# Two attention layers with LSTM, routed heads, RNN and mixture of experts

A Trainium2 kernel in Tile, and a series of changes to it. Each change is traced through the code, then its result is given.

The kernel runs a first attention layer with an LSTM and routed heads, a second attention layer, and at the end `rnn_moe`, a 512-step recurrence with routed experts. In `rnn_moe` each pass of the step loop traces one `rnn_step` and then calls `consume()`, while the generators `rnn_project`, `chunk`, `rank`, `tiles` and `collect` are resumed one yield at a time through `advance`. TensorE, ScalarE and VectorE keep the traced order under `manual_schedule`; evacuations of PSUM queued with `later` are traced by the next `consume()`. Sixteen steps fill one `ring`, eight chunks make a block of 128 steps, and each block is routed to at most 31 expert tiles through the DRAM tiles `xs` and `ys`. Waits between engines and DMAs come from the recorded reads and writes of each tile, and PSUM tags such as `pd` and `gu` have two slots each.

## The inputs

The reference program's inputs, by name, type and shape:

~~~text
x: float32 [8, 512, 256]
cond_1024: float32 [8, 256]
L0_cond_weight: float32 [1, 256, 256, 1]
L0_attn_adj_rows: int32 [32768]
L0_attn_adj_cols: int32 [32768]
L0_attn_adj_vals: float32 [32768]
L0_attn_wq: float32 [256, 64]
L0_attn_wk: float32 [256, 64]
L0_attn_wv_w: float32 [256, 256]
L0_attn_wv_b: float32 [256]
L0_attn_qkv_w: float32 [256, 1536]
L0_attn_out_w: float32 [512, 256]
L0_attn_out_b: float32 [256]
L0_attn_conv_w: float32 [8, 1, 33, 1]
L0_cond2_Wx: float32 [256, 1024]
L0_cond2_Wh: float32 [256, 1024]
L0_cond2_b: float32 [1024]
L0_ffn_Wq: float32 [256, 1024]
L0_ffn_bq: float32 [1024]
L0_ffn_Wk: float32 [256, 1024]
L0_ffn_bk: float32 [1024]
L0_ffn_Wv: float32 [256, 1024]
L0_ffn_bv: float32 [1024]
L0_ffn_Wr: float32 [256, 16]
L0_ffn_br: float32 [16]
L0_ffn_Wo: float32 [256, 256]
L0_ffn_bo: float32 [256]
L1_cond_base_up: float32 [256, 256]
L1_cond_base_down: float32 [256, 256]
L1_cond_ln_gamma: float32 [256]
L1_cond_ln_beta: float32 [256]
L1_cond_W1: float32 [256, 256]
L1_cond_bias1: float32 [256]
L1_cond_W2: float32 [256, 8192]
L1_cond_bias2: float32 [8192]
L1_attn_norm_weight: float32 [256]
L1_attn_w_qkv: float32 [3072, 256]
L1_attn_w_out: float32 [256, 1024]
L1_attn_persist_mem: float32 [16, 4, 64]
L1_cond2_Wx: float32 [256, 256]
L1_cond2_Wh: float32 [256, 256]
L1_cond2_b: float32 [256]
L1_ffn_gate_w: float32 [256, 16]
L1_ffn_gate_b: float32 [16]
L1_ffn_shared_wg: float32 [256, 128]
L1_ffn_shared_wu: float32 [256, 128]
L1_ffn_shared_wd: float32 [128, 256]
L1_ffn_experts_wg: float32 [16, 256, 128]
L1_ffn_experts_wu: float32 [16, 256, 128]
L1_ffn_experts_wd: float32 [16, 128, 256]
~~~

## The kernel

This version passes the check below. Parts that the changes do not touch are left out, as marked.

~~~python
from contextlib import ExitStack
import numpy as np
import concourse.bass as bass
import concourse.tile as tile
from concourse import mybir
from concourse.masks import make_causal_mask, make_identity
F32 = mybir.dt.float32
I32 = mybir.dt.int32
U32 = mybir.dt.uint32
AF = mybir.ActivationFunctionType
ALU = mybir.AluOpType
AX = mybir.AxisListType
PSUM = bass.MemoryType.PSUM
DRAM = bass.MemoryType.DRAM
P = 128
B = 8
S = 512
D = 256
E = 32768
NEG = -1.0e30
GT = 16
TB = 128
class State:
    def __init__(self, tc, inp, es):
        self.tc, self.nc, self.inp = tc, tc.nc, inp
        nc = self.nc
        c = es.enter_context(tc.tile_pool(name="const", bufs=1))
        self.ident = c.tile([P, P], F32, name="ident")
        make_identity(nc, self.ident)
        self.ones = c.tile([P, P], F32, name="ones")
        nc.vector.memset(self.ones, 1.0)
        self.cols = c.tile([P, 10], F32, name="cols")
        nc.sync.dma_start(out=self.cols, in_=inp["cols"])
        self.cond = c.tile([B, D], F32, name="cond")
        nc.sync.dma_start(out=self.cond, in_=inp["cond"])
        self.condT = c.tile([P, 2, B], F32, name="condT")
        condp = c.tile([B, D], F32, name="condp")
        nc.sync.dma_start(out=condp, in_=inp["cond_p"])
        self.h0T = c.tile([P, 2, B], F32, name="h0T")
        self.xT = c.tile([P, 2, B, S], F32, name="xT")
        with tc.tile_pool(name="c_ps", bufs=1, space=PSUM) as ps:
            pt = ps.tile([P, 2, B], F32, name="pt")
# ... lines 43 to 45 left out
            ph = ps.tile([P, 2, B], F32, name="ph")
# ... lines 47 to 49 left out
    def pool(self, es, name, bufs=1, space=None):
        if space is None:
            return es.enter_context(self.tc.tile_pool(name=name, bufs=bufs))
        return es.enter_context(self.tc.tile_pool(name=name, bufs=bufs, space=space))
def bcast_rows(ap, parts, dims, offset=0):
    return bass.AP(ap.tensor, ap.offset + offset, [[0, parts]] + [list(d) for d in dims])
def load_kp(nc, pool, src, name, n, k=2, eng=None):
    t = pool.tile([P, k, n], F32, name=name)
    (eng or nc.sync).dma_start(out=t, in_=src.rearrange("(k p) n -> p k n", p=P))
    return t
def nystrom(K, dr, denseT, xgT):
# ... lines 61 to 63 left out
    H, PR, M = 8, 4, 64
    with ExitStack() as es:
# ... lines 66 to 76 left out
        toep = npool.tile([P, H, 160], F32, name="toep")
        skew = dr.tile([P * 2297], F32, name="skew")
# ... lines 79 to 82 left out
        eyes = npool.tile([P, PR, M], F32, name="eyes")
# ... lines 84 to 87 left out
        eye = npool.tile([P, 3, PR, M], F32, name="eye")
        for n, f in enumerate((7.0, 15.0, 13.0)):
            nc.gpsimd.tensor_scalar(eye[:, n], eyes, f, None, ALU.mult)
        halves = npool.tile([P, 2], F32, name="halves")
# ... lines 92 to 94 left out
        mx = npool.tile([P, 2], F32, name="mx")
        nc.vector.memset(mx, 0.0)
        pooled = npool.tile([P, 2, S], F32, name="pooled")
# ... lines 98 to 104 left out
        qlT = big.tile([P, PR, S], F32, name="qlT", tag="big")
        klT = big.tile([P, PR, S], F32, name="klT", tag="big")
        for pr in range(PR):
            for dst, base, sc in ((qlT, 0, 1.0 / 64.0), (klT, 512, 1.0 / 8.0)):
                pl = ps.tile([P, S], F32, name="pl", tag="mm")
# ... lines 110 to 112 left out
        a2 = big.tile([P, PR, B, M], F32, name="a2", tag="big")
        st2 = npool.tile([P, PR, B], F32, name="st2")
        s2 = npool.tile([P, PR, B], F32, name="s2")
        cm = npool.tile([2, PR], F32, name="cm")
        for pr in range(PR):
            p2 = pp.tile([P, B, M], F32, name="p2", tag="po")
# ... lines 119 to 129 left out
            pc = pq.tile([2, S], F32, name="pc", tag="pq")
# ... lines 131 to 134 left out
        pm = pq.tile([1, 2, P], F32, name="pm", tag="pq")
        for i in range(2):
            nc.tensor.transpose(pm[:, i, :], mx[:, i : i + 1], ident)
        m12 = npool.tile([1, 2], F32, name="m12")
        nc.vector.tensor_reduce(m12, pm, AX.X, ALU.max)
        rsc = npool.tile([1, 1], F32, name="rsc")
        nc.vector.tensor_tensor(rsc, m12[:, 0:1], m12[:, 1:2], ALU.mult)
        nc.vector.reciprocal(rsc, rsc)
        pb = pq.tile([P, 1], F32, name="pb", tag="pq")
        mm(pb, ones[0:1, :], rsc, start=True, stop=True)
        rs = npool.tile([P, 1], F32, name="rs")
        nc.vector.tensor_copy(rs, pb)
        def pairs(lhs, rhs, name):
            po = pv.tile([P, PR, M], F32, name=name, tag="pv")
            for hh in range(2):
                r = slice(hh * 64, hh * 64 + 64)
                for pr in range(PR):
                    mm(po[r, pr, :], lhs[r, pr, :], rhs[r, pr, :], start=True, stop=True)
            return po
        X = npool.tile([P, PR, M], F32, name="X")
        nc.vector.tensor_copy(X, a2[:, :, 0, :])
        pX = pairs(X, eyes, "pX")
        XT = npool.tile([P, PR, M], F32, name="XT")
        nc.scalar.copy(XT, pX)
        Z = zp.tile([P, PR, M], F32, name="Z", tag="Z")
        ZT = zp.tile([P, PR, M], F32, name="ZT", tag="ZT")
        nc.vector.tensor_scalar(Z, XT, rs, None, ALU.mult)
        nc.vector.tensor_scalar(ZT, X, rs, None, ALU.mult)
        for it in range(6):
            py = pairs(XT, Z, "py")
            pyt = pairs(Z, XT, "pyt")
            T = zp.tile([P, PR, M], F32, name="T", tag="T")
            YT = zp.tile([P, PR, M], F32, name="YT", tag="YT")
            nc.vector.scalar_tensor_tensor(T, py, -1.0, eye[:, 0], ALU.mult, ALU.add)
            nc.scalar.copy(YT, pyt)
            for n in (1, 2):
                px = pairs(YT, T, "px")
                T = zp.tile([P, PR, M], F32, name="T", tag="T")
# ... lines 173 to 175 left out
            Z = zp.tile([P, PR, M], F32, name="Z", tag="Z")
            ZT = zp.tile([P, PR, M], F32, name="ZT", tag="ZT")
            nc.vector.tensor_scalar(Z, pz, 0.25, None, ALU.mult)
            nc.scalar.activation(ZT, pzt, AF.Copy, scale=0.25)
        qT = big.tile([P, PR, S], F32, name="qT", tag="big")
        kT = big.tile([P, PR, S], F32, name="kT", tag="big")
        for pr in range(PR):
            for dst, base, sc in ((kT, 512, 1.0), (qT, 0, 1.0 / 8.0)):
                pl = ps.tile([P, S], F32, name="pl2", tag="mm")
# ... lines 185 to 187 left out
        v = big.tile([P, 4, S], F32, name="v", tag="big")
        for c in range(4):
            pl = ps.tile([P, S], F32, name="pl3", tag="mm")
# ... lines 191 to 193 left out
        kv = npool.tile([P, PR, M], F32, name="kv")
        for pr in range(PR):
            p3 = ps.tile([P, S], F32, name="p3", tag="mm")
# ... lines 197 to 199 left out
            nm = sp.tile([P, 1], F32, name="nm")
            sm = sp.tile([P, 1], F32, name="sm")
            e3 = sp.tile([P, S], F32, name="e3")
# ... lines 203 to 205 left out
            pt3 = pt_.tile([P, 4, P], F32, name="pt3", tag="pt")
            for c in range(4):
                nc.tensor.transpose(pt3[:, c, :], e3[:, c * P : (c + 1) * P], ident)
            e3T = sp.tile([P, 4, P], F32, name="e3T")
            nc.vector.tensor_copy(e3T, pt3)
            pkv = pq.tile([P, M], F32, name="pkv", tag="pq")
# ... lines 212 to 216 left out
        a1T = big.tile([P, PR, S], F32, name="a1T", tag="big")
        for c in range(4):
            a1 = sp.tile([P, PR, 2, M], F32, name="a1")
            mx1 = sp.tile([P, 2, PR], F32, name="mx1")
            for hh in range(2):
                r = slice(hh * 64, hh * 64 + 64)
                p1 = ps.tile([P, PR, M], F32, name="p1", tag="mm")
# ... lines 224 to 228 left out
            sm1 = sp.tile([P, H], F32, name="sm1")
# ... lines 230 to 233 left out
            pt1 = pt_.tile([P, PR, P], F32, name="pt1", tag="pt")
# ... lines 235 to 238 left out
        W2 = npool.tile([P, PR, M], F32, name="W2")
        nc.vector.tensor_copy(W2, pw)
        oT = big.tile([P, PR, S], F32, name="oT", tag="big")
        for pr in range(PR):
            po = pp.tile([P, S], F32, name="po", tag="po")
# ... lines 244 to 252 left out
        for dc in range(2):
            pg = ps.tile([P, S], F32, name="pg", tag="mm")
# ... lines 255 to 257 left out
def modulated(K, denseT):
# ... lines 259 to 261 left out
    with ExitStack() as es:
# ... lines 263 to 269 left out
        for b in range(B):
            t = ep.tile([P, 2, 512], F32, name="et", tag="et")
# ... lines 272 to 275 left out
        eps = tp.tile([B, 1], F32, name="eps")
        nc.vector.memset(eps, 1e-8)
        ysT = tp.tile([P, 2, B], F32, name="ysT")
        nc.vector.tensor_scalar(ysT, K.condT, 1.0 / 16.0, None, ALU.mult)
        ys2 = tp.tile([P, 2, B], F32, name="ys2")
        nc.vector.tensor_tensor(ys2, ysT, ysT, ALU.mult)
        sqw = tp.tile([P, 2, D], F32, name="sqw")
        nc.vector.tensor_tensor(sqw, wT, wT, ALU.mult)
        pss = pq.tile([B, D], F32, name="pss", tag="pq")
        for k in range(2):
            mm(pss, ys2[:, k, :], sqw[:, k, :], start=(k == 0), stop=(k == 1))
        rdn = tp.tile([B, D], F32, name="rdn")
        nc.scalar.activation(rdn, pss, AF.Sqrt, bias=eps)
        nc.vector.reciprocal(rdn, rdn)
        sel = tp.tile([B, B, P], F32, name="sel")
        nc.vector.tensor_copy(sel, ident[0:B, 0:B].unsqueeze(2).to_broadcast([B, B, P]))
        for b in range(B):
            pn = pq.tile([P, D], F32, name="pn", tag="pq")
            mm(pn, sel[:, b, :], rdn, start=True, stop=True)
            wn = sp.tile([P, 2, D], F32, name="wn", tag="wn")
            for k in range(2):
                nc.vector.scalar_tensor_tensor(wn[:, k, :], wT[:, k, :], ysT[:, k, b : b + 1], pn, ALU.mult, ALU.mult)
            for dc in range(2):
                pd = ps.tile([P, 2, D], F32, name="pd", tag="mm")
# ... lines 300 to 304 left out
        for b in range(B):
            for dc in range(2):
                pt = ps.tile([P, 2, 2, P], F32, name="pt", tag="mm")
# ... lines 308 to 312 left out
def edge_sums(K, enc0, ps, pq, dr, alpha):
    nc, inp = K.nc, K.inp
    mm = nc.tensor.matmul
    NE = E // P
    with ExitStack() as es:
        xp = K.pool(es, "x")
        sp = K.pool(es, "x_s", 3)
        rows = xp.tile([P, NE], I32, name="rows")
        colsi = xp.tile([P, NE], I32, name="colsi")
        vals = xp.tile([P, NE], F32, name="vals")
# ... lines 323 to 326 left out
        half = xp.tile([P, NE], I32, name="half")
        rhi = xp.tile([P, NE], F32, name="rhi")
        rlo = xp.tile([P, NE], F32, name="rlo")
# ... lines 330 to 333 left out
        iota = xp.tile([P, 32], F32, name="iota")
        nc.gpsimd.iota(iota, [[1, 32]], base=0, channel_multiplier=0, allow_small_or_imprecise_dtypes=True)
        rf = xp.tile([P, NE], F32, name="rf")
        cf = xp.tile([P, NE], F32, name="cf")
        cn = xp.tile([P, NE], F32, name="cn")
        idx = xp.tile([P, NE], I32, name="idx")
# ... lines 340 to 346 left out
        gath = xp.tile([P, NE], F32, name="gath")
        q0 = xp.tile([64, S], F32, name="q0")
        k0 = xp.tile([64, S], F32, name="k0")
        for dst, w, sc in ((q0, wq, 1.0 / 8.0), (k0, wk, 1.0)):
            pl = ps.tile([64, S], F32, name="pl4", tag="mm")
# ... lines 352 to 354 left out
        sdr = dr.tile([S * S, 1], F32, name="sdr")
        sc0 = xp.tile([P, 4, S], F32, name="sc0")
        for c in range(4):
            pl = ps.tile([P, S], F32, name="pl5", tag="mm")
# ... lines 359 to 371 left out
        pA = pq.tile([32, 16], F32, name="pA", tag="pA")
        GR = 16
        for g in range(NE // GR):
            gs = slice(g * GR, (g + 1) * GR)
            ohh = sp.tile([P, GR, 32], F32, name="ohh")
            ohl = sp.tile([P, GR, 16], F32, name="ohl")
            nc.vector.tensor_tensor(ohh, rhi[:, gs].unsqueeze(2).to_broadcast([P, GR, 32]), iota.unsqueeze(1).to_broadcast([P, GR, 32]), ALU.is_equal)
            nc.vector.tensor_tensor(ohl, rlo[:, gs].unsqueeze(2).to_broadcast([P, GR, 16]), iota[:, 0:16].unsqueeze(1).to_broadcast([P, GR, 16]), ALU.is_equal)
            con = sp.tile([P, GR], F32, name="con")
# ... lines 381 to 385 left out
        A32 = xp.tile([32, 16], F32, name="A32")
        nc.vector.tensor_copy(A32, pA)
        wide = xp.tile([32, 32, 16], F32, name="wide")
# ... lines 389 to 391 left out
        pr = ps.tile([P, S], F32, name="pr", tag="mm")
        mm(pr, K.ones[0:32, :], wide.rearrange("p h l -> p (h l)"), start=True, stop=True)
        nmA = xp.tile([P, 1], F32, name="nmA")
        smA = xp.tile([P, 1], F32, name="smA")
# ... lines 396 to 399 left out
def l0_attention(K, es, states):
# ... lines 401 to 404 left out
    denseT = dp.tile([P, 2, B, S], F32, name="denseT")
    xgT = dp.tile([P, 2, S], F32, name="xgT")
    alpha = dp.tile([P, S], F32, name="alpha")
    wvw = dp.tile([P, 2, D], F32, name="wvw")
    nc.sync.dma_start(out=wvw, in_=inp["wv_w"].rearrange("(k p) n -> p k n", p=P))
    def gating(gp, pp):
        TT, STT = nc.vector.tensor_tensor, nc.vector.scalar_tensor_tensor
        for t in range(0, S, GT):
            ts = slice(t, t + GT)
            d, x = denseT[:, :, :, ts], xT[:, :, :, ts]
            e, v, sg = [gp.tile([P, 2, B, GT], F32, name=n, tag=n) for n in ("e", "v", "sg")]
            pv = pp.tile([P, 2, B * GT], F32, name="pv", tag="pv")
# ... lines 417 to 439 left out
    with ExitStack() as e1:
# ... lines 441 to 445 left out
        with ExitStack() as e2:
# ... lines 447 to 449 left out
            enc0 = wp.tile([P, 2, S], F32, name="enc0")
# ... lines 451 to 463 left out
def lstm_weights(K, wp):
# ... lines 465 to 467 left out
    bias = wp.tile([P, 1024], F32, name="bias")
# ... lines 469 to 477 left out
def lstm(K, hT, rest, weights, extra):
# ... lines 479 to 481 left out
    STT = nc.vector.scalar_tensor_tensor
    XB = GT
    RB = 8
    with ExitStack() as es:
# ... lines 486 to 492 left out
        h0 = wp.tile([P, 2, B], F32, name="h0")
        nc.vector.tensor_scalar(h0, K.h0T, 2.0, None, ALU.mult)
        pick = ident.rearrange("p (b t) -> p t b", b=B)
        pga = [psg.tile([P, 3, 64], F32, name=f"pga{i}") for i in range(2)]
        pgo = [psg.tile([P, 64], F32, name=f"pgo{i}") for i in range(2)]
        for t in (*pga, *pgo):
            nc.vector.memset(t, 0.0)
        X = sp.tile([P, 4, 2, B], F32, name="X", tag="X")
        nc.vector.memset(X[:, 3], 0.0)
        def project(t0):
            xw = xp.tile([P, 1024], F32, name="xw", tag="xw")
            px = psx.tile([P, 1024], F32, name="px", tag="px")
            xc = xp.tile([P, 2, P], F32, name="xc", tag="xc")
# ... lines 506 to 516 left out
        def seed(t, xw):
            tt = t % XB
            for j in range(4):
                mm(pga[t % 2][32 * j : 32 * j + B], pick[:, tt, :], xw[:, j * 256 : j * 256 + 192], start=True, stop=False)
            for j in range(4):
                mm(pgo[t % 2][32 * j : 32 * j + B], pick[:, tt, :], xw[:, j * 256 + 192 : j * 256 + 256], start=True, stop=False)
# ... lines 523 to 530 left out
        E = mybir.EngineType
        es.enter_context(K.tc.manual_schedule(engines={E.PE, E.Activation, E.DVE}))
        for t in range(S):
            if t % RB == 0:
                last = ring
                ring = rp.tile([P, RB, 2, B], F32, name="ring", tag="ring")
# ... lines 537 to 546 left out
            G = sp.tile([P, 4, 2, 32], F32, name="G", tag="G")
# ... lines 548 to 550 left out
            to = sp.tile([P, 2, B], F32, name="to", tag="to")
            nc.scalar.activation(to, G[:, 3, :, 0:B], AF.Tanh)
            pr = sp.tile([P, 2, 2, B], F32, name="pr", tag="pr")
            STT(pr, X[:, 0:2], 1.0, X[:, 2:4], ALU.add, ALU.mult)
            X = sp.tile([P, 4, 2, B], F32, name="X", tag="X")
            STT(X[:, 3], pr[:, 1], 0.5, pr[:, 0], ALU.mult, ALU.add)
            th = sp.tile([P, 2, B], F32, name="th", tag="th")
# ... lines 558 to 573 left out
def routed_heads(K, hT, T):
# ... lines 575 to 577 left out
    NH, NA = 16, 4
    with ExitStack() as es:
# ... lines 580 to 590 left out
        br = wp.tile([B, NH], F32, name="br")
        nc.sync.dma_start(out=br, in_=inp["moh_br"].partition_broadcast(B))
        hsum = wp.tile([P, 2, B], F32, name="hsum")
        nc.vector.tensor_reduce(hsum, hT, AX.X, ALU.add)
        pl = pj.tile([B, NH], F32, name="pl", tag="pj")
        for k in range(2):
            mm(pl, hsum[:, k, :], wr[:, k, :], start=(k == 0), stop=(k == 1))
        lg = wp.tile([B, NH], F32, name="lg")
        nc.vector.scalar_tensor_tensor(lg, pl, 1.0 / S, br, ALU.mult, ALU.add)
        nm = wp.tile([B, 1], F32, name="nm")
        sm = wp.tile([B, 1], F32, name="sm")
# ... lines 602 to 605 left out
        top = wp.tile([B, 8], F32, name="top")
        topi = wp.tile([B, 8], U32, name="topi")
        nc.vector.max(out=top, in_=lg)
        nc.vector.max_index(out=topi, in_max=top, in_values=lg)
        gi = wp.tile([B, 2, NA], F32, name="gi")
# ... lines 611 to 616 left out
        gd = wp.tile([B, B, 2, NA], F32, name="gd")
        for b in range(B):
            nc.vector.tensor_scalar(gd[:, b], gi, ident[0:B, b : b + 1], None, ALU.mult)
        pb = pj.tile([P, B, 2, NA], F32, name="pb", tag="pj")
        mm(pb.rearrange("p b i n -> p (b i n)"), ones[0:B, :], gd.rearrange("p b i n -> p (b i n)"), start=True, stop=True)
        gb = wp.tile([P, B, 2, NA], F32, name="gb")
        nc.vector.tensor_copy(gb, pb)
        gs = wp.tile([P, B, 2], F32, name="gs")
# ... lines 625 to 627 left out
        gq = wp.tile([P, B], F32, name="gq")
        nc.vector.scalar_tensor_tensor(gq, gs[:, :, 0], 1.0 / 8.0, gs[:, :, 0], ALU.mult, ALU.mult)
        gh = wp.tile([P, B, 2, 2], F32, name="gh")
# ... lines 631 to 634 left out
        pcol = wp.tile([P, 2], F32, name="pcol")
        nc.gpsimd.iota(pcol, [[P, 2]], base=0, channel_multiplier=1, allow_small_or_imprecise_dtypes=True)
        pmod = wp.tile([P, 2], F32, name="pmod")
# ... lines 638 to 641 left out
        wof = wp.tile([P, B, 2, NA], I32, name="wof")
        for k in range(2):
            nc.vector.tensor_scalar(wof[:, :, k, :], gb[:, :, 1, :], float(D), pcol[:, k : k + 1], ALU.mult, ALU.add)
        bof = wp.tile([P, B, 4], I32, name="bof")
        nc.vector.tensor_scalar(bof[:, :, 0], gs[:, :, 1], 64.0, pmod[:, 1:2], ALU.mult, ALU.add)
        pm32 = wp.tile([P, 1], F32, name="pm32")
# ... lines 648 to 650 left out
        W, Q, V, SM, ET, OT = {}, {}, {}, {}, {}, {}
        def gather(b):
            w = gp.tile([P, 2, NA, 192], F32, name="w", tag="w")
            bs = gp.tile([P, 4, 3], F32, name="bs", tag="bs")
# ... lines 655 to 670 left out
        def prepare(b):
            w, bs = W[b]
            wr_ = gp.tile([P, 2, 2, 2, P], F32, name="wq", tag="wq")
# ... lines 674 to 679 left out
            bg = gp.tile([P, 4], F32, name="bg", tag="bg", bufs=3)
# ... lines 681 to 683 left out
        def project(b, i):
            w, bs, wr_, bg = W[b]
            if i == 0:
                Q[b] = qp.tile([P, 2, 2, S], F32, name="qk", tag="qk")
            for h in range(2):
                pp = pj.tile([P, S], F32, name="pp", tag="pj")
                for k in range(2):
                    mm(pp, wr_[:, k, i, h], hT[:, k, b, :], start=(k == 0), stop=(k == 1))
                if i == 0:
                    nc.scalar.activation(Q[b][:, i, h, :], pp, AF.Identity, bias=bg[:, h : h + 1], scale=gq[:, b : b + 1])
                else:
                    nc.scalar.activation(Q[b][:, i, h, :], pp, AF.Identity, bias=bs[:, h, 1:2])
        def values(b):
            w = W[b][0]
            v = V[b] = qp.tile([P, 4, NA, 64], F32, name="v", tag="v")
            for cc in range(2):
                pv = pj.tile([P, 2, NA, 64], F32, name="pv", tag="pj")
                for c in range(2):
                    at = (2 * cc + c) * P
                    for k in range(2):
                        mm(pv[:, c], hT[:, k, b, at : at + P], w[:, k, :, 128:192], start=(k == 0), stop=(k == 1))
                nc.vector.tensor_copy(v[:, 2 * cc : 2 * cc + 2], pv)
        def scores(b, c):
            pe = [psc.tile([P, S], F32, name="pe", tag="pe") for _ in range(NA)]
# ... lines 708 to 711 left out
            nm = sp.tile([P, NA], F32, name="nm", tag="nm")
            su = sp.tile([P, NA], F32, name="su", tag="su")
            rc = sp.tile([P, NA], F32, name="rc", tag="rc")
            sm = SM[b, c] = [mp.tile([P, S], F32, name="sm", tag="sm") for _ in range(NA)]
# ... lines 716 to 722 left out
        def transposes(b, c):
            sm = SM.pop((b, c))
            ET[b, c] = []
            for a in range(NA):
                pt = ptr.tile([P, 4, P], F32, name="pt", tag="pt")
                for j in range(4):
                    nc.tensor.transpose(pt[:, j, :], sm[a][:, j * P : (j + 1) * P], ident)
                t = ep.tile([P, 4, P], F32, name="eT", tag="eT")
                (nc.scalar.copy if a % 2 else nc.vector.tensor_copy)(t, pt)
                ET[b, c].append(t)
        def average(b, c):
            eT, bg = ET.pop((b, c)), W[b][3]
            if c == 0:
                OT[b] = qp.tile([P, 2, S], F32, name="oT", tag="oT")
            po = pj.tile([P, 2, P], F32, name="po", tag="pj")
            for pr in range(2):
                for j in range(4):
                    for f in range(2):
                        a = 2 * pr + f
                        mm(po[64 * f : 64 * f + 64, pr, :], V[b][:, j, a, :], eT[a][:, j, :], start=(j == 0), stop=(j == 3))
            for pr in range(2):
                nc.scalar.activation(OT[b][:, pr, c * P : (c + 1) * P], po[:, pr, :], AF.Identity, bias=bg[:, 2 + pr : 3 + pr], scale=gh[:, b, 0, pr : pr + 1])
        def output(b):
            for dc in range(2):
                px = pj.tile([P, S], F32, name="px", tag="pj")
                for pr in range(2):
                    mm(px, wo[:, pr, dc * P : (dc + 1) * P], OT[b][:, pr, :], start=(pr == 0), stop=(pr == 1))
                nc.vector.scalar_tensor_tensor(xT[:, dc, b, :], px, K.cols[:, 4 + dc : 5 + dc], xT[:, dc, b, :], ALU.add, ALU.add)
# ... lines 751 to 757 left out
        for n in range(len(units) + 2):
            if n < len(units):
# ... lines 760 to 770 left out
                if n == 9:
                    T.constants(K, wp, pj.tile([64, D], F32, name="ppv", tag="pj"))
# ... lines 773 to 779 left out
class Layer1:
    def __init__(self, K, es, wd):
# ... lines 782 to 786 left out
        self.cos = wp.tile([P, S], F32, name="cos")
        self.sin = wp.tile([P, S], F32, name="sin")
        self.pmk = wp.tile([P, 4, 2, 4], F32, name="pmk")
        self.pmkd = wp.tile([P, 4, 2, 16], F32, name="pmkd")
        self.pmo = wp.tile([64, D], F32, name="pmo")
        self.mask = wp.tile([P, 4 + S], F32, name="mask")
# ... lines 793 to 796 left out
    def constants(self, K, pool, bank):
        nc = K.nc
        nc.gpsimd.memset(self.mask[:, 0 : 4 + S - P], 0.0)
        make_causal_mask(nc, self.mask[:, 4 + S - P : 4 + S], NEG)
        pmv = pool.tile([P, 8, 64], F32, name="pmv")
        nc.sync.dma_start(out=pmv, in_=K.inp["pm_v"])
        for pr in range(8):
            nc.tensor.matmul(bank, pmv[:, pr, :], self.wout[:, pr, :], start=(pr == 0), stop=(pr == 7))
        nc.vector.tensor_copy(self.pmo, bank)
def adaptive_hidden(K, hT):
    nc, inp = K.nc, K.inp
    mm = nc.tensor.matmul
    with ExitStack() as es:
# ... lines 810 to 812 left out
        gam = wp.tile([B, D], F32, name="gam")
        bet = wp.tile([B, D], F32, name="bet")
        nc.sync.dma_start(out=gam, in_=inp["ln_gamma"].partition_broadcast(B))
        nc.sync.dma_start(out=bet, in_=inp["ln_beta"].partition_broadcast(B))
        st = wp.tile([B, 2], F32, name="st")
        xm = wp.tile([B, D], F32, name="xm")
        sq = wp.tile([B, D], F32, name="sq")
        eps = wp.tile([B, 1], F32, name="eps")
# ... lines 821 to 830 left out
        cT = wp.tile([P, 2, B], F32, name="cT")
        pt = ps.tile([P, 2, B], F32, name="pt", tag="ps")
# ... lines 833 to 835 left out
        for m in range(2):
            ph = ps.tile([P, B], F32, name="ph", tag="ps")
# ... lines 838 to 840 left out
def adaptive_weights(K, wd, hT):
    nc, inp = K.nc, K.inp
    mm = nc.tensor.matmul
    with ExitStack() as es:
        sp = K.pool(es, "d_s", 2)
        ps = K.pool(es, "d_ps", 1, PSUM)
        for n in range(16):
            c = slice(n * S, (n + 1) * S)
            w2 = sp.tile([P, 2, S], F32, name="w2")
            nc.sync.dma_start(out=w2, in_=inp["ada_w2"][:, c].rearrange("(k p) n -> p k n", p=P))
            b2 = sp.tile([B, S], F32, name="b2")
            nc.sync.dma_start(out=b2, in_=inp["ada_b2"][c].partition_broadcast(B))
            pw = ps.tile([B, S], F32, name="pw", tag="ps")
# ... lines 854 to 856 left out
            ws = sp.tile([B, S], F32, name="ws")
# ... lines 858 to 860 left out
class Attention:
    def __init__(self, K, T, es):
        self.K, self.T, nc = K, T, K.nc
        yp = self.yp = K.pool(es, "t_y", 1)
        self.eps = yp.tile([P, 1], F32, name="eps")
# ... lines 866 to 879 left out
    def bank(self, shape, name):
        return self.pmm.tile(shape, F32, name=name, tag="mm")
    def adapt(self, b):
        K, T, nc, mm = self.K, self.T, self.K.nc, self.K.nc.tensor.matmul
        ab = self.hp.tile([8, 4, D], F32, name="ab", tag="ab")
        nc.sync.dma_start(out=ab, in_=T.wd[b].rearrange("(s r d) -> r s d", s=4, r=8))
        Wd = self.yp.tile([P, 2, D], F32, name="Wd")
        Wu = self.yp.tile([P, 2, D], F32, name="Wu")
# ... lines 888 to 892 left out
        mid = self.yp.tile([P, 2, S], F32, name="mid", tag="mid")
# ... lines 894 to 899 left out
    def residual(self, b):
        K, nc, mm = self.K, self.K.nc, self.K.nc.tensor.matmul
        y = self.yp.tile([P, 2, S], F32, name="y")
        for m in range(2):
            py = self.bank([P, S], "py")
            for k in range(2):
                mm(py, self.Wu[:, k, m * P : (m + 1) * P], self.mid[:, k, :], start=(k == 0), stop=(k == 1))
            nc.vector.tensor_tensor(y[:, m, :], py, K.xT[:, m, b, :], ALU.add)
        self.y = y
    def norm(self, b):
        K, nc, mm, y = self.K, self.K.nc, self.K.nc.tensor.matmul, self.y
        sq = self.yp.tile([P, 2, S], F32, name="sq", tag="mid")
# ... lines 912 to 915 left out
        rstd = self.yp.tile([P, S], F32, name="rstd")
        nc.scalar.activation(rstd, pn, AF.Sqrt, bias=self.eps, scale=1.0 / D)
        nc.vector.reciprocal(rstd, rstd)
        hn = self.hn[b] = self.hp.tile([P, 2, S], F32, name="hn", tag="hn")
        for k in range(2):
            nc.vector.scalar_tensor_tensor(hn[:, k, :], y[:, k, :], K.cols[:, 8 + k : 9 + k], rstd, ALU.mult, ALU.mult)
    def rotated(self, b, g, i):
        K, T, nc, mm = self.K, self.T, self.K.nc, self.K.nc.tensor.matmul
        off = 4 * i
        t = self.qp.tile([P, 2, off + S], F32, name="kt" if i else "qt", tag="kt" if i else "qt")
# ... lines 926 to 928 left out
        A, R = [], []
        for h in range(2):
# ... lines 931 to 933 left out
            a = self.rp.tile([P, S], F32, name="ra", tag="ra")
            r = self.rp.tile([P, S], F32, name="rr", tag="rr")
# ... lines 936 to 941 left out
    def values(self, b, g):
        T, nc, mm = self.T, self.K.nc, self.K.nc.tensor.matmul
        v = self.v[b, g] = self.vp.tile([P, 4, D], F32, name="v", tag="v")
        for cc in range(2):
            pv = self.bank([P, 2, D], "pv")
            for i in range(2):
                at = (2 * cc + i) * P
                for k in range(2):
                    mm(pv[:, i, :], self.hn[b][:, k, at : at + P], T.wqkv[:, k, 2048 + g * D : 2048 + (g + 1) * D], start=(k == 0), stop=(k == 1))
            nc.scalar.copy(v[:, 2 * cc : 2 * cc + 2, :], pv)
    def scores(self, b, g, c):
# ... lines 953 to 958 left out
        pe = [self.psc.tile([P, S], F32, name="pe", tag="pe") for _ in range(4)]
# ... lines 960 to 963 left out
        sm = [self.mp.tile([P, 4 + S], F32, name="sm", tag="sm") for _ in range(4)]
        nm = self.sp.tile([P, 4], F32, name="nm", tag="nm")
        su = self.sp.tile([P, 4], F32, name="su", tag="su")
        if lo:
# ... lines 968 to 970 left out
            first = self.sp.tile([P, 4], F32, name="first", tag="first")
# ... lines 972 to 981 left out
        rc = self.sp.tile([P, 4], F32, name="rc", tag="rc")
# ... lines 983 to 986 left out
        if g == 0:
            self.pme[b, c] = self.sp.tile([P, 16, 4], F32, name="pme", tag=f"pme{c}", bufs=2)
# ... lines 989 to 991 left out
    def transposes(self, b, g, c):
        K, nc = self.K, self.K.nc
        sm = self.sm.pop((b, g, c))
        eT = self.eT[b, g, c] = []
        for a in range(4):
            pt = self.ptr.tile([P, 4, P], F32, name="pt", tag="pt")
            for j in range(c + 1):
                nc.tensor.transpose(pt[:, j, :], sm[a][:, 4 + j * P : 4 + (j + 1) * P], K.ident)
            t = self.ep.tile([P, 4, P], F32, name="eT", tag="eT")
            (nc.scalar.copy if a == 3 else nc.vector.tensor_copy)(t[:, 0 : c + 1, :], pt[:, 0 : c + 1, :])
            eT.append(t)
    def average(self, b, g, c):
        nc, mm = self.K.nc, self.K.nc.tensor.matmul
        eT, v = self.eT.pop((b, g, c)), self.v[b, g]
        if c == 0:
            self.oT[b, g] = self.op.tile([P, 2, S], F32, name="oT", tag="oT")
        po = self.bank([P, 2, P], "po")
        for pr in range(2):
            for j in range(c + 1):
                for f in range(2):
                    a = 2 * pr + f
                    mm(po[64 * f : 64 * f + 64, pr, :], v[:, j, 64 * a : 64 * a + 64], eT[a][:, j, :], start=(j == 0), stop=(j == c))
        nc.scalar.copy(self.oT[b, g][:, :, c * P : (c + 1) * P], po)
    def output(self, b, dc):
        K, T, nc, mm = self.K, self.T, self.K.nc, self.K.nc.tensor.matmul
        if dc == 0:
# ... lines 1018 to 1020 left out
            self.eM = self.yp.tile([64, S], F32, name="eM")
# ... lines 1022 to 1029 left out
def l1_attention(K, T):
    with ExitStack() as es:
        A = Attention(K, T, es)
# ... lines 1033 to 1064 left out
XB = 16
NB = S // TB
def chunk_x(K, M, n, tag):
    xc = M.hp.tile([P, 2, P], F32, name=tag, tag=tag)
    for k in range(2):
        K.nc.gpsimd.tensor_copy(xc[:, k].rearrange("p (b t) -> p b t", b=B), K.xT[:, k, :, n * XB : (n + 1) * XB])
    return xc
def rnn_project(K, M):
    for n in range(1, S // XB):
        xc = chunk_x(K, M, n, "xp")
        yield 0
        px = M.psx.tile([P, D], F32, name="px", tag="px")
        for k in range(2):
            K.nc.tensor.matmul(px, xc[:, k], M.wx[:, k, :], start=(k == 0), stop=(k == 1))
            if k == 1:
                M.later(lambda n=n, px=px: K.nc.vector.tensor_tensor(M.xw[:, n, :], px, M.rbias, ALU.add))
            yield 1
def rnn_seed(K, M, t):
    pick = K.ident.rearrange("p (b t) -> p t b", b=B)
    for j in range(4):
        K.nc.tensor.matmul(
            M.pg[t % 2][32 * j : 32 * j + B], pick[:, t % XB, :], M.xw[:, t // XB, 64 * j : 64 * j + 64], start=True, stop=False
        )
def rnn_step(K, M, t):
    nc, mm = K.nc, K.nc.tensor.matmul
    at = t % XB
    if at == 0:
        M.last, M.ring = M.ring, M.rg.tile([P, XB, 2, 32], F32, name="ring", tag="ring")
# ... lines 1093 to 1099 left out
    h = M.hp.tile([P, 64], F32, name="h", tag="h")
    nc.scalar.activation(h, pg, AF.Tanh)
    nc.vector.transpose(M.ring[:, at].rearrange("p k b -> p (k b)"), h)
class Experts:
    NE = 16
    def __init__(self, K, M, nb):
        self.K, self.M, self.nb = K, M, nb
        self.xs, self.ys = M.xs[nb % 2], M.ys[nb % 2]
        self.hr, self.acc = [], []
        self.top, self.topi = self.rp("top", [8, 8]), self.rp("topi", [8, 8], U32)
    def rp(self, name, shape, dt=F32):
        return self.M.rp.tile([P] + shape, dt, name=name, tag=name)
    def chunk(self, c, ring):
        K, M, NE = self.K, self.M, self.NE
        nc, mm, later = K.nc, K.nc.tensor.matmul, M.later
        t0 = self.nb * TB + c * XB
        hT = M.hp.tile([P, 2, B, XB], F32, name="hT", tag="hT")
        for k in range(2):
            nc.gpsimd.tensor_copy(hT[:, k], ring[:, :, k, 0:B].rearrange("p t b -> p b t"))
        xc = chunk_x(K, M, t0 // XB, "xc")
        hk = [hT[:, k].rearrange("p b t -> p (b t)") for k in range(2)]
        yield 0
        yield 0
        po = M.pd.tile([P, D + NE], F32, name="po", tag="pd")
        pr, pt = po[:, D:], po[:, 0:D].rearrange("p (k t) -> p k t", k=2)
        for k in range(2):
            mm(pr, hk[k], M.wr[:, k, :], start=(k == 0), stop=(k == 1))
        for k in range(2):
            nc.tensor.transpose(pt[:, k, :], hk[k], K.ident)
        hr = M.ap.tile([P, D], F32, name="hr", tag="hr", bufs=18)
        self.hr.append(hr)
        rl = M.sp.tile([P, NE], F32, name="rl", tag="rl")
        def logits():
            nc.vector.tensor_tensor(rl, pr, M.rb, ALU.add)
            nc.scalar.activation(rl, rl, AF.Sigmoid)
            nc.scalar.copy(hr, po[:, 0:D])
        later(logits)
        pw = M.pgu.tile([P, 2, P], F32, name="pw", tag="gu")
        mm(pw[:, 0], M.wg[:, 0, :], hk[0], start=True, stop=False)
        yield 1
        mm(pw[:, 0], M.wg[:, 1, :], hk[1], start=False, stop=True)
        for k in range(2):
            mm(pw[:, 1], M.wu[:, k, :], hk[k], start=(k == 0), stop=(k == 1))
        a = M.sp.tile([P, P], F32, name="a", tag="a")
        def act():
            nc.scalar.activation(a, pw[:, 0], AF.Sigmoid)
            nc.vector.max(out=self.top[:, c, :], in_=rl)
            nc.vector.max_index(out=self.topi[:, c, :], in_max=self.top[:, c, :], in_values=rl)
            nc.vector.tensor_tensor(a, pw[:, 0], a, ALU.mult)
        later(act)
        yield 1
        later(lambda: nc.vector.tensor_tensor(a, pw[:, 1], a, ALU.mult))
        yield 0
        yield 0
        pd = M.pd.tile([P, D], F32, name="pd", tag="pd")
        mm(pd, a, M.wd, start=True, stop=False)
        yield 1
        pj = pd.rearrange("p (j k r) -> p k j r", j=4, k=2)
        for k in range(2):
            mm(pj[:, k], xc[:, k], K.ident, start=False, stop=(k == 1))
        acc = M.ap.tile([P, D], F32, name="acc", tag="acc", bufs=22)
        self.acc.append(acc)
        later(
            lambda: nc.vector.tensor_tensor(
                acc.rearrange("p (j k r) -> p j k r", j=4, k=2),
                pd.rearrange("p (j k r) -> p j k r", j=4, k=2),
                hr.rearrange("p (k j r) -> p j k r", j=4, k=2),
                ALU.add,
            )
        )
        yield 1
    def rank(self):
        K, M, NE, NT, rp, top = self.K, self.M, self.NE, self.M.NT, self.rp, self.top
        nc, mm, C = K.nc, K.nc.tensor.matmul, TB // XB
        ti = rp("ti", [C, 2])
        nc.vector.tensor_copy(ti, self.topi[:, :, 0:2])
# ... lines 1176 to 1196 left out
        pk = M.psx.tile([P, C + 1, NE], F32, name="pk", tag="px")
        mm(pk[:, 0:C, :].rearrange("p c e -> p (c e)"), M.before, both.rearrange("p c e -> p (c e)"), start=True, stop=False)
        mm(pk[:, 0:C, :].rearrange("p c e -> p (c e)"), K.ones, run[:, 0:C, :].rearrange("p c e -> p (c e)"), start=False, stop=True)
        mm(pk[:, C, :], K.ones, run[:, C, :], start=True, stop=True)
        yield 0
        ni, nt, end, base = rp("ni", [NE], I32), rp("nt", [NE]), rp("end", [NE]), rp("base", [NE])
        nc.vector.tensor_scalar(ni, pk[:, C, :], 127.0, None, ALU.add)
        nc.vector.tensor_scalar(ni, ni, 7, None, ALU.arith_shift_right)
        nc.vector.tensor_copy(nt, ni)
# ... lines 1206 to 1210 left out
        rk = rp("rk", [C, NE])
        nc.vector.tensor_tensor(rk, pk[:, 0:C, :], base.unsqueeze(1).to_broadcast([P, C, NE]), ALU.add)
        self.row, rf = rp("row", [C, 2], I32), rp("rf", [C, 2])
        for i in range(2):
# ... lines 1215 to 1231 left out
        le = M.rp.tile([P, NT, NE], F32, name="le", tag="le", bufs=1)
        nc.vector.tensor_tensor(le, end.unsqueeze(1).to_broadcast([P, NT, NE]), M.tile.unsqueeze(2).to_broadcast([P, NT, NE]), ALU.is_le)
        yield 0
        ex = rp("ex", [NT])
        nc.vector.tensor_reduce(ex, le, AX.X, ALU.add)
        yield 0
        nc.vector.tensor_scalar(ex, ex, float(NE - 1), float(P), ALU.min, ALU.mult)
        self.wrow = rp("wrow", [NT], I32)
        nc.vector.tensor_scalar(self.wrow, ex, M.pcol, None, ALU.add)
        rs = rp("rs", [C])
# ... lines 1242 to 1247 left out
    def tiles(self):
        K, M, NT = self.K, self.M, self.M.NT
        nc, mm, later = K.nc, K.nc.tensor.matmul, M.later
        W, X, G, A, T = {}, {}, {}, {}, {}
        def fetch(m):
            W[m] = M.wp.tile([P, 768], F32, name="w", tag="w")
            nc.gpsimd.indirect_dma_start(
                out=W[m], out_offset=None, in_=M.experts, in_offset=bass.IndirectOffsetOnAxis(ap=self.wrow[:, m : m + 1], axis=0)
            )
            X[m] = M.sp.tile([P, D], F32, name="x", tag="x")
            nc.sync.dma_start(out=X[m], in_=self.xs[m * P : (m + 1) * P, :])
        def turn(m, k):
            if k == 0:
                T[m] = M.pxt.tile([P, 2, P], F32, name="pt", tag="xt"), M.sp.tile([P, 2, P], F32, name="xT", tag="xT")
            pt, xT = T[m]
            nc.tensor.transpose(pt[:, k, :], X[m][:, k * P : (k + 1) * P], K.ident)
            later(lambda: nc.scalar.copy(xT[:, k, :], pt[:, k, :]))
            if k == 1:
                T.pop(m)
                X[m] = xT
        def gate(m, k):
            if k == 0:
                G[m] = M.pgu.tile([P, 2, P], F32, name="pg", tag="gu")
            mm(G[m].rearrange("p g i -> p (g i)"), X[m][:, k, :], W[m][:, k * D : (k + 1) * D], start=(k == 0), stop=(k == 1))
            if k == 1:
                X.pop(m)
                later(lambda: act(m, G.pop(m)))
        def act(m, pg):
            a = A[m] = M.sp.tile([P, P], F32, name="ea", tag="ea")
            nc.scalar.activation(a, pg[:, 0, :], AF.Sigmoid)
            nc.vector.tensor_tensor(a, pg[:, 0, :], a, ALU.mult)
            nc.vector.tensor_tensor(a, pg[:, 1, :], a, ALU.mult)
        def back(m):
            pa = M.pd.tile([P, P], F32, name="pa", tag="pd")
            nc.tensor.transpose(pa, A.pop(m), K.ident)
            aT = A[m] = M.sp.tile([P, P], F32, name="aT", tag="aT")
            later(lambda: nc.vector.tensor_copy(aT, pa))
        def down(m):
            py = M.pd.tile([P, D], F32, name="py", tag="pd")
            mm(py, A.pop(m), W.pop(m)[:, 2 * D : 3 * D], start=True, stop=True)
            def keep():
                y = M.sp.tile([P, D], F32, name="y", tag="y")
                nc.scalar.copy(y, py)
                nc.sync.dma_start(out=self.ys[m * P : (m + 1) * P, :], in_=y)
            later(keep)
        for m in range(3):
            fetch(m)
        yield 1
# ... lines 1296 to 1298 left out
        for m in range(NT + 2):
            for n in range(3):
                if n < 2 and m < NT:
                    gate(m, n)
                    if m + 1 < NT:
                        turn(m + 1, n)
                    yield 1
                if n == 2:
                    if 0 <= m - 2 < NT:
                        down(m - 2)
                    if 0 <= m - 1 < NT:
                        back(m - 1)
                    if m + 3 < NT:
                        fetch(m + 3)
                    yield 1
    def collect(self):
        K, M, nc = self.K, self.M, self.K.nc
        C, Y = TB // XB, {}
        for c in range(C + 2):
            if c < C:
                for i in range(2):
                    y = Y[c, i] = M.sp.tile([P, D], F32, name="yg", tag="yg", bufs=6)
# ... lines 1321 to 1333 left out
def rnn_moe(K, out):
    nc, inp = K.nc, K.inp
    with ExitStack() as es:
        wp = K.pool(es, "m_w")
        M = Scope()
        M.NT = (2 * B * TB + 16 * (P - 1)) // P
        dr = K.pool(es, "m_dram", 1, DRAM)
        M.xs = [dr.tile([M.NT * P, D], F32, name=f"xs{i}") for i in range(2)]
        M.ys = [dr.tile([M.NT * P, D], F32, name=f"ys{i}") for i in range(2)]
        zero = wp.tile([P, D], F32, name="zero")
# ... lines 1344 to 1351 left out
        M.rbias = wp.tile([P, D], F32, name="rbias")
        nc.sync.dma_start(out=M.rbias, in_=inp["rnn_b"].partition_broadcast(P))
        M.wr = load_kp(nc, wp, inp["gate_w"], "wr", 16)
        M.rb = wp.tile([P, 16], F32, name="rb")
# ... lines 1356 to 1358 left out
        M.wd = wp.tile([P, D], F32, name="wd")
        nc.sync.dma_start(out=M.wd, in_=inp["shared_wd"])
        M.iota = wp.tile([P, 16], F32, name="iota")
        M.tile = wp.tile([P, M.NT], F32, name="tile")
        M.pcol = wp.tile([P, 1], F32, name="pcol")
        col = wp.tile([P, P], F32, name="col")
        for t, n, m in ((M.iota, 16, 0), (M.tile, M.NT, 0), (M.pcol, 1, 1), (col, P, 0)):
            nc.gpsimd.iota(t, [[1, n]], base=0, channel_multiplier=m, allow_small_or_imprecise_dtypes=True)
        M.before = wp.tile([P, P], F32, name="before")
        nc.vector.tensor_scalar(M.before, col, M.pcol, None, ALU.is_gt)
        M.out = out
        M.xw = wp.tile([P, S // XB, D], F32, name="xw")
# ... lines 1371 to 1378 left out
        M.pg = [psg.tile([P, 64], F32, name=f"pg{i}") for i in range(2)]
        for t in M.pg:
            nc.vector.memset(t, 0.0)
        M.pxt = K.pool(es, "m_xt", 1, PSUM)
        M.pgu = K.pool(es, "m_gu", 2, PSUM)
        M.pd = K.pool(es, "m_pd", 2, PSUM)
        M.ring = None
        xc = chunk_x(K, M, 0, "xp")
        px = M.psx.tile([P, D], F32, name="px", tag="px")
        for k in range(2):
            nc.tensor.matmul(px, xc[:, k], M.wx[:, k, :], start=(k == 0), stop=(k == 1))
        nc.vector.tensor_tensor(M.xw[:, 0, :], px, M.rbias, ALU.add)
        due = []
        M.later = due.append
        rnn_seed(K, M, 0)
        E = mybir.EngineType
        def consume():
            now = due[:]
            due.clear()
            for f in now:
                f()
        def advance(queue):
            while queue:
                used = next(queue[0], None)
                if used is not None:
                    return used
                queue.pop(0)
            return 0
        big, ranks, chunks, gathers = [rnn_project(K, M)], [], [], []
        def ranked(x):
            yield from x.rank()
            for _ in range(20):
                yield 0
            big.append(tiled(x))
        def tiled(x):
            yield from x.tiles()
            gathers.append(x.collect())
        with K.tc.manual_schedule(engines={E.PE, E.Activation, E.DVE}):
            for t in range(S):
                at = t % XB
                if t % TB == 0:
                    blk = Experts(K, M, t // TB)
                rnn_step(K, M, t)
                consume()
# ... lines 1423 to 1425 left out
                if at == XB - 1:
                    chunks.append(blk.chunk(t % TB // XB, M.ring))
                    if t % TB == TB - 1:
                        def late(x=blk, ring=M.ring):
                            yield from x.chunk(TB // XB - 1, ring)
                            ranks.append(ranked(x))
                        chunks[-1] = late()
            while chunks or ranks or big or gathers:
                consume()
# ... lines 1435 to 1438 left out
NAMES = [
# ... lines 1440 to 1445 left out
def two_layers_kernel(tc, *args):
    inp, out = dict(zip(NAMES, args)), args[-1]
    with ExitStack() as es:
        K = State(tc, inp, es)
        with tc.tile_pool(name="wd", bufs=1, space=DRAM) as dp, ExitStack() as eh:
            wd = dp.tile([B, 8192], F32, name="wd")
            gT = eh.enter_context(tc.tile_pool(name="gT", bufs=1, side="right")).tile([P, 2, B], F32, name="gT")
            el = eh.enter_context(ExitStack())
            def states():
                hp = eh.enter_context(tc.tile_pool(name="hT", bufs=1, side="right"))
                lw = el.enter_context(tc.tile_pool(name="l_w", bufs=1, side="right"))
                return hp.tile([P, 2, B, S], F32, name="hT"), lw
# ... lines 1458 to 1462 left out
            with ExitStack() as e1:
                T = Layer1(K, e1, wd)
# ... lines 1465 to 1468 left out
def rope_tables():
    d = 64
    inv = np.float32(1.0) / np.power(np.float32(10000.0), np.arange(0, d, 2, dtype=np.float32) / np.float32(d))
    ang = np.tile(np.arange(S, dtype=np.float32)[None, :] * inv.astype(np.float32)[:, None], (4, 1))
    return np.cos(ang), np.sin(ang)
FEATURES = np.arange(D).reshape(4, 2, 32).transpose(1, 0, 2).reshape(D)
def lay_out(i):
    i = {k: np.asarray(v) for k, v in i.items()}
    F = FEATURES
    def two(n):
        v = i[n] if n == "L1_cond_bias1" else i[n][F]
        return v.reshape(2, P).T
    def heads(n):
        return i["L0_ffn_" + n].reshape(D, 16, 64)[F].transpose(1, 0, 2)
    def gates(w):
        w = w.reshape(w.shape[:-1] + (4, 4, 64))
        return w[..., [0, 1, 3, 2], :, :].swapaxes(-2, -3).reshape(w.shape[:-3] + (1024,))
    def rank_major(w):
        w = w.reshape(w.shape[:-1] + (4, D, 8)).swapaxes(-1, -2)
        return np.stack([w[..., n, :, F].transpose(1, 2, 0) if n % 2 == 0 and w.ndim > 3 else w[..., n, :, :][..., F] if n % 2 == 0 else w[..., n, :, :] for n in range(4)], -3).reshape(w.shape[:-3] + (-1,))
# ... lines 1489 to 1500 left out
    def rotary(w):
        r = w[:2048].reshape(2, 4, 4, 32, 2, D).transpose(0, 1, 4, 2, 3, 5).reshape(2048, D)
        return np.concatenate([r, w[2048:]], 0)
# ... lines 1504 to 1562 left out
def kernel(**inputs):
# ... lines 1564 to 1568 left out
    for name in NAMES:
        a = np.ascontiguousarray(laid[name])
        arrays[f"in_{name}_dram"] = a
        args.append(nc.dram_tensor(f"in_{name}_dram", a.shape, mybir.dt.from_np(a.dtype), kind="ExternalInput").ap())
    args.append(nc.dram_tensor("out_0_dram", (B, S, D), F32, kind="ExternalOutput").ap())
# ... lines 1574 to 1578 left out
~~~

## The check

Each version is built for the chip and then run in the instruction-level simulator with its race detector on. The run must end, and the outputs must be finite and agree with the reference within bounds. A version can fail by a data race (a PSUM bank conflict among them), a semaphore race, a deadlock, NaN or inf, wrong values, a read of memory that it has not written, or a refusal by the build. The simulator fills memory that was never written with NaN and refuses most reads of bytes that still belong to an earlier tile. Tile gives a tile its slot at its first write; tiles of one tag take their slots in the order in which the code first writes them, while other ready work may be reordered; a deadlock over slots is found when the kernel is built.

## Change 1, to the kernel above

~~~diff
--- before.py
+++ after.py
@@ -1258,13 +1258,12 @@
             nc.sync.dma_start(out=X[m], in_=self.xs[m * P : (m + 1) * P, :])
         def turn(m, k):
             if k == 0:
-                T[m] = M.pxt.tile([P, 2, P], F32, name="pt", tag="xt"), M.sp.tile([P, 2, P], F32, name="xT", tag="xT")
-            pt, xT = T[m]
-            nc.tensor.transpose(pt[:, k, :], X[m][:, k * P : (k + 1) * P], K.ident)
-            later(lambda: nc.scalar.copy(xT[:, k, :], pt[:, k, :]))
+                T[m] = M.pxt.tile([P, 2, P], F32, name="pt", tag="xt")
+            nc.tensor.transpose(T[m][:, k, :], X[m][:, k * P : (k + 1) * P], K.ident)
             if k == 1:
-                T.pop(m)
-                X[m] = xT
+                pt = T.pop(m)
+                X[m] = M.sp.tile([P, 2, P], F32, name="xT", tag="xT")
+                later(lambda: nc.scalar.copy(X[m], pt))
         def gate(m, k):
             if k == 0:
                 G[m] = M.pgu.tile([P, 2, P], F32, name="pg", tag="gu")
@@ -1407,8 +1406,6 @@
         big, ranks, chunks, gathers = [rnn_project(K, M)], [], [], []
         def ranked(x):
             yield from x.rank()
-            for _ in range(20):
-                yield 0
             big.append(tiled(x))
         def tiled(x):
             yield from x.tiles()
~~~

This change has `turn` transpose both halves into one `pt` and queue a single copy into an `xT` made at the second half, and it removes the twenty idle yields before `big.append(tiled(x))`. Two things are to be checked: whether the deferred copy finds the `xT` tile in `X[m]` and is issued before `gate(m, 0)` reads it, and whether `fetch` reads `self.xs` and `self.wrow` only after `rank` has written them.

Both transposes write halves of one `pt`. Only the call with `k == 1` stores the new `xT` in `X[m]`, after its transpose has taken the old `X[m]` as input. The queued `nc.scalar.copy(X[m], pt)` looks `X[m]` up when `consume` calls it, and `X.pop(m)` stands only in `gate(m, 1)`. `gate(0, 0)` lies one yield after `turn(0, 1)`, and every later `gate(m, 0)` two yields after `turn(m, 1)`. `consume()` runs in each pass of both loops, so the copy is traced before the gate matmuls and finds `xT`. The single `xt` slot of `M.pxt` holds too: `turn(m + 1, 0)` comes after `gate(m, 0)`, hence after the copy that reads the old `pt`.

`ranked` exhausts `x.rank()` by `yield from` before it reaches `big.append(tiled(x))`, and `fetch` runs only inside that new generator. What `rank` writes to `self.wrow` and `self.xs` is therefore traced first, and `fetch` waits on those recorded writes. The twenty yields issued no instruction and added no wait.

Verdict: it passes the check.

Result: the version passed the check.

## Change 2, on top of change 1

~~~diff
--- before.py
+++ after.py
@@ -1423,8 +1423,8 @@
                 if at == XB - 1:
                     chunks.append(blk.chunk(t % TB // XB, M.ring))
                     if t % TB == TB - 1:
-                        def late(x=blk, ring=M.ring):
-                            yield from x.chunk(TB // XB - 1, ring)
+                        def late(x=blk):
+                            yield from x.chunk(TB // XB - 1, M.ring)
                             ranks.append(ranked(x))
                         chunks[-1] = late()
             while chunks or ranks or big or gathers:
~~~

This change drops the `ring` default argument of `late`, so that the block's last chunk takes `M.ring` when the generator body first runs. Two things are to be checked: whether `M.ring` at that moment is still the tile that holds the last `XB` steps of block `x`, and whether every slice that `chunk` copies from that ring into `hT` has been written by then.

`rnn_step` replaces the ring whenever `at == 0`, by `M.last, M.ring = M.ring, M.rg.tile(`. For block 0, `chunks[-1] = late()` is the last statement of pass 127, and creating a generator runs none of its body. The body starts in pass 128 or later, and `rnn_step(K, M, t)` stands ahead of `consume()` and the lines after it in pass 128. `M.ring` read there is the tile for steps 128 to 143. The tile with steps 112 to 127 is no longer `M.ring`.

`chunk` copies `ring[:, :, k, 0:B]`, all sixteen slices, into `hT`. `rnn_step` fills one slice per step, through `M.ring[:, at]`. The preceding chunk has eight yields in sixteen passes, so `late` starts in pass 128, when only slice 0 is written. Slices 1 to 15 are written by instructions traced after the GpSimd copy, which therefore does not wait for them. Their bytes still belong to an earlier `ring`, and the read is refused. A chip would route and transform stale hidden states there.

Verdict: it reads memory that it has not written, or goes out of bounds.

Result: the version read memory that it had not written, or went out of bounds.

~~~text
RuntimeError: Attempt to read data for sbuf tensor ring_40516 (id: 5647) accessed memory that's potentially conflicting with
  - ring_39625 (line 1092, 
~~~

## Change 3, on top of change 1

~~~diff
--- before.py
+++ after.py
@@ -1406,6 +1406,8 @@
         big, ranks, chunks, gathers = [rnn_project(K, M)], [], [], []
         def ranked(x):
             yield from x.rank()
+            for _ in range(20):
+                yield 0
             big.append(tiled(x))
         def tiled(x):
             yield from x.tiles()
~~~

This change puts back the twenty idle yields between the end of `rank` and `big.append(tiled(x))`, while `turn` keeps its single copy per tile. Two things are to be checked: whether `collect` still releases the `acc` tiles before later calls of `chunk` need their slots, and whether the deferred copy in `turn` fills the `xT` held in `X[m]` before `gate(m, 0)` reads it.

Four blocks of eight chunks make 32 `acc` tiles for `bufs=22`. The 23rd belongs to the chunk appended in pass 367 and needs the first one, which `collect` of block 0 must release. That block's last chunk starts in pass 128. Of the 240 passes from 128 to 367, fifteen chunks mark 60 with `yield 1`, leaving 180. The last chunk's eight yields, the twenty idle ones and the 1 + 2·31 + 33 = 96 printed yields of `tiles` use at most 124 of them, which leaves at least 56 for `rank`, the first turns of `tiles` and the ten rounds of `collect`. `turn` contains no yield, so its single copy shifts none of these passes from those of the kernel above, which has the same twenty yields and passes the check; the slot is released in time.

`turn(0, 1)` stores `xT` in `X[0]` and queues `nc.scalar.copy(X[m], pt)`; then comes one yield, and after it `gate(0, 0)`. For other tiles two yields lie between `turn(m, 1)` and `gate(m, 0)`. `consume()` runs in every pass, so the copy is traced first. `X.pop(m)` comes only in `gate(m, 1)`, so the lookup finds `xT`, and the gate matmul waits on that write.

Verdict: it passes the check.

Result: the version passed the check.

## Change 4, to the kernel above

~~~diff
--- before.py
+++ after.py
@@ -1132,7 +1132,7 @@
         def logits():
             nc.vector.tensor_tensor(rl, pr, M.rb, ALU.add)
             nc.scalar.activation(rl, rl, AF.Sigmoid)
-            nc.scalar.copy(hr, po[:, 0:D])
+            nc.scalar.copy(hr, pt.rearrange("p k t -> p (k t)"))
         later(logits)
         pw = M.pgu.tile([P, 2, P], F32, name="pw", tag="gu")
         mm(pw[:, 0], M.wg[:, 0, :], hk[0], start=True, stop=False)
@@ -1407,8 +1407,6 @@
         big, ranks, chunks, gathers = [rnn_project(K, M)], [], [], []
         def ranked(x):
             yield from x.rank()
-            for _ in range(20):
-                yield 0
             big.append(tiled(x))
         def tiled(x):
             yield from x.tiles()
~~~

This change has `logits` copy `hr` from `pt`, flattened by `rearrange`, instead of from `po[:, 0:D]`, and removes the twenty idle yields before `big.append(tiled(x))`. Two things are to be checked: whether the flattened `pt` names the same columns of `po` in the same order, and whether `fetch` reads `self.xs` and `self.wrow` only after `rank` has written them.

`pt` is `po[:, 0:D].rearrange("p (k t) -> p k t", k=2)`: 256 columns of `po` seen as two groups of 128, column `128 * k + t` at index `(k, t)`. Flattening with `"p k t -> p (k t)"` puts index `(k, t)` back at `128 * k + t`, so the copy reads columns 0 to 255 with step 1, the same as `po[:, 0:D]`. Both transposes have filled these columns before `later(logits)`, and `pr` occupies columns 256 to 271 outside them. `logits` closes over the local `pt`, which `chunk` binds only once, so the call made by the next `consume()` sees this view. `hr` receives the same values in the same order.

`big.append(tiled(x))` stands after `yield from x.rank()`, so the generator whose body calls `fetch` exists only when `rank` has run out. The write `nc.vector.tensor_scalar(self.wrow, ex, M.pcol, None, ALU.add)` and the writes of `rank` into `self.xs` precede `fetch` in the trace. Its DMAs wait on those recorded writes. The removed yields held no instruction.

Verdict: it passes the check.

Result: the version passed the check.

## Change 5, to the kernel above

~~~diff
--- before.py
+++ after.py
@@ -1407,8 +1407,6 @@
         big, ranks, chunks, gathers = [rnn_project(K, M)], [], [], []
         def ranked(x):
             yield from x.rank()
-            for _ in range(20):
-                yield 0
             big.append(tiled(x))
         def tiled(x):
             yield from x.tiles()
~~~

This change removes the twenty idle yields in `ranked`, so that `tiled(x)` joins `big` as soon as `rank` ends. Two things are to be checked: whether `fetch` reads `self.xs` and `self.wrow` only after the writes issued in `rank`, and whether the `M.pgu` and `M.pd` tiles that `tiles` now takes earlier, beside those of `chunk`, get slots without a cycle in the fixed engine orders.

`ranked` finishes `yield from x.rank()` before `big.append(tiled(x))`, and `fetch` is called only in the body of `tiles`. The writes of `self.wrow` and `self.xs` are thus traced ahead of every `fetch`. The Trainium skill's page on DMA requires a DMA to wait for the completion of the write it reads, and the recorded dependency supplies that wait. The twenty yields supplied none.

`M.pgu` has two slots. `chunk` holds one for `pw`, and chunks are sixteen passes apart. `G[m]` holds the other; `act` is queued at `gate(m, 1)` and traced by the `consume()` before `gate(m + 1, 0)`. That makes two.

`M.pd` has two slots as well, and `down` and `back` fill both in one stretch, read in the next `consume()`. `po` spans one stretch of `chunk` and `pd` two, and all three end in `yield 1`, which `advance` returns as `used`. Such a pass is reported as spent wherever `tiles` begins. Every slot wait then points to readers traced earlier, so no circle forms.

Verdict: it passes the check.

Result: the version passed the check.
